# A change to a kernel

A Trainium2 kernel in raw Bass. Each change is traced through the code before it is run; then its result is given, and at the end why.

## The inputs

From the reference program:

~~~python
kernel_name = 'mk_prb_d4_jaxref_r8_6595e9'
~~~

The reference program's inputs, by name, type and shape:

~~~text
L0_attn_z: float32 [8, 256, 128]
L0_attn_wq: float32 [128, 64]
L0_attn_wk: float32 [128, 64]
L0_attn_wv: float32 [128, 64]
L0_attn_fcq_w: float32 [64, 1024]
L0_attn_fcq_b: float32 [1024]
L0_attn_fck_w: float32 [64, 1024]
L0_attn_fck_b: float32 [1024]
L0_attn_fcv_w: float32 [64, 1024]
L0_attn_fcv_b: float32 [1024]
L0_attn_fco_w: float32 [1024, 128]
L0_attn_fco_b: float32 [128]
L0_ffn_ln_g: float32 [128]
L0_ffn_ln_b: float32 [128]
L0_ffn_w_qkv_l: float32 [128, 1536]
L0_ffn_w_out_l: float32 [512, 128]
L0_ffn_null_q: float32 [128]
L0_ffn_rt_q: float32 [1, 128]
L0_ffn_rt_kv: float32 [1, 128]
L0_ffn_rms_g: float32 [128]
L0_ffn_w_q_h: float32 [128, 512]
L0_ffn_w_kv_h: float32 [128, 8, 128]
L0_ffn_null_kv: float32 [2, 8, 64]
L0_ffn_w_out_h: float32 [512, 128]
L1_attn_Wq: float32 [256, 128]
L1_attn_Wk: float32 [256, 128]
L1_attn_Wv: float32 [1024, 128]
L1_attn_Wk_enc: float32 [256, 128]
L1_attn_Wv_enc: float32 [1024, 128]
L1_attn_Wout: float32 [128, 1024]
L1_ffn_w_router: float32 [8, 128]
L1_ffn_w1: float32 [8, 128, 176]
L1_ffn_w2: float32 [8, 176, 128]
L1_ffn_w3: float32 [8, 128, 176]
L2_attn_w_qkv: float32 [384, 128]
L2_attn_w_proj: float32 [128, 128]
L2_attn_b_proj: float32 [128]
L2_ffn_Wr: float32 [128, 8]
L2_ffn_W1: float32 [8, 128, 512]
L2_ffn_W2: float32 [8, 512, 128]
L3_attn_W_in: float32 [512, 128]
L3_attn_conv_w: float32 [256, 1, 4]
L3_attn_conv_b: float32 [256]
L3_attn_W_x: float32 [33, 256]
L3_attn_A_log: float32 [256, 16]
L3_attn_D_param: float32 [256]
L3_attn_W_dt: float32 [256, 1]
L3_attn_b_dt: float32 [256]
L3_attn_W_out: float32 [128, 256]
L3_ffn_qweights: int32 [6, 128, 128]
L3_ffn_scales: float32 [6, 128, 8]
L3_ffn_biases: float32 [6, 128]
L3_ffn_lora_a: float32 [6, 32, 128]
L3_ffn_lora_b: float32 [6, 128, 32]
L3_ffn_ln_gamma: float32 [3, 128]
L3_ffn_ln_beta: float32 [3, 128]
~~~

## The kernel

This version passes the check below. Parts that the changes do not touch are left out, as marked.

~~~python
from contextlib import ExitStack, contextmanager
import numpy as np
import concourse.bass as bass
from concourse import mybir
F32 = mybir.dt.float32
I32 = mybir.dt.int32
BF16 = mybir.dt.bfloat16
ALU = mybir.AluOpType
ACT = mybir.ActivationFunctionType
AXX = mybir.AxisListType.X
BATCH, SEQ, DIM = 8, 256, 128
P = 128
TOKENS = BATCH * SEQ
TILES = TOKENS // P
SUB = SEQ // P
CHUNK = 512
CHUNKS = TOKENS // CHUNK
# ... lines 18 to 36 left out
L3_IN, L3_N, L3_CONV = 256, 16, 4
L3_DC = L3_IN // P
L3_R, L3_GROUP, L3_LIN = 32, 16, 6
PARTS, PART_ROWS = 3, 32
SPREAD_K = PARTS * PART_ROWS
# ... lines 42 to 45 left out
def signals(nc, *names):
    with ExitStack() as held:
        sems = {n: held.enter_context(nc.semaphore(n)) for n in names}
        yield Names(**sems)
        for s in sems.values():
            nc.sync.sem_clear(s)
        nc.all_engine_barrier()
# ... lines 53 to 63 left out
def layer_norm_stage(nc, k, loads=(), first=None):
    with signals(nc, "x_loaded", "weights_loaded", "dve_step", "moments_ready", "rstd_ready", "tile_normed", "group_turned", "group_saved") as s:
        with nc.Block() as block:
            @block.sync
            def _(sp):
                if first is not None:
                    sp.dma_start(k.x[:, :, :], first).then_inc(s.x_loaded, 16)
                    sp.dma_start(k.ident[:, :], k.dram["ident"]).then_inc(s.x_loaded, 16)
                for dst, src in loads:
                    sp.dma_start(dst, src).then_inc(s.weights_loaded, 16)
                if loads:
                    sp.wait_ge(s.weights_loaded, 16 * len(loads))
            @block.vector
            def _(dve):
                step = Steps(dve, s.dve_step)
                if first is not None:
                    dve.wait_ge(s.x_loaded, 32)
                for t in range(TILES):
                    step.add(nc.vector.bn_stats(k.stats[:, t, :], k.x[:, t, :]))
                step.wait()
                for t in range(TILES):
                    step.add(nc.vector.bn_aggr(k.moments[:, t, :], k.stats[:, t, :]))
                step.wait()
                step.add(nc.vector.tensor_scalar(k.rstd[:, :], k.moments[:, :, 1], LN_EPS, None, ALU.add))
                step.wait()
                nc.vector.reciprocal(k.rstd[:, :], k.rstd[:, :]).then_inc(s.moments_ready, 1)
                dve.wait_ge(s.rstd_ready, 1)
                for t in range(TILES):
                    nc.vector.tensor_scalar(k.xn[:, t, :], k.x[:, t, :], k.moments[:, t, 0:1], k.rstd[:, t:t + 1],
                                            ALU.subtract, ALU.mult).then_inc(s.tile_normed, 1)
            @block.tensor
            def _(pe):
                if first is not None:
                    pe.wait_ge(s.x_loaded, 32)
                for g in range(CHUNKS):
                    pe.wait_ge(s.tile_normed, CT * (g + 1))
                    if g >= 2:
                        pe.wait_ge(s.group_saved, g - 1)
                    for j in range(CT):
                        last = nc.tensor.transpose(bank(k, g % 2)[:, P * j:P * (j + 1)], k.xn[:, CT * g + j, :], k.ident[:, :])
                    last.then_inc(s.group_turned, 1)
            @block.scalar
            def _(act):
                act.wait_ge(s.moments_ready, 1)
                nc.scalar.activation(k.rstd[:, :], k.rstd[:, :], ACT.Sqrt).then_inc(s.rstd_ready, 1)
                for g in range(CHUNKS):
                    act.wait_ge(s.group_turned, g + 1)
                    nc.scalar.activation(k.xnT[:, CHUNK * g:CHUNK * (g + 1)], bank(k, g % 2)[:, :], ACT.Copy).then_inc(s.group_saved, 1)
def layer0_prepare_stage(nc, k, w):
    with signals(nc, "dve_step", "moments_ready", "factors_ready", "light_normed", "rms_normed", "turned", "saved", "logits_made", "logits_saved", "route_dve", "route_act",
                 "fused_made", "fused_saved", "nullw_made", "act_step", "pool_step", "scaled", "values_turned", "values_saved",
                 "folded", "folded_saved", "bias_made", "bias_summed", "bias_added", "mask_cast", "null_weighted") as s:
        with nc.Block() as block:
# ... lines 117 to 172 left out
            def _(act):
# ... lines 174 to 191 left out
                nc.scalar.activation(w.null_out[0:8, :], bank(k, 4)[0:8, 0:P], ACT.Copy).then_inc(s.act_step, 1)
                nc.scalar.activation(w.qkbias[:, 0, :], w.qkbias[:, 0, :], ACT.Copy, scale=HD ** -0.5).then_inc(s.act_step, 1)
                nc.scalar.preload_act_table_set("natural_log_exp_and_others")
                for i in range(1, DESCENTS - BATCH * DESCENTS_PER_SEQ):
# ... lines 196 to 200 left out
            def _(pool):
                nc.gpsimd.memset(w.null_out[:, :], 0.0).then_inc(s.pool_step, 1)
                nc.gpsimd.memset(k.null_probsT[:, :], 0.0).then_inc(s.pool_step, 1)
                for weights in (w.qkv_l, w.qkv_h):
                    nc.gpsimd.tensor_scalar(weights[:, 0, :], weights[:, 0, :], HD ** -0.5, None, ALU.mult).then_inc(s.scaled, 1)
                nc.gpsimd.tensor_copy(k.window_rows[:, :], k.window_f32[:, 0:P]).then_inc(s.mask_cast, 1)
                nc.gpsimd.tensor_copy(k.window_cols[:, :], k.window_f32[:, P:P + 2 * SEQ]).then_inc(s.mask_cast, 1)
                pool.wait_ge(s.bias_summed, 1)
                nc.gpsimd.tensor_tensor(k.x[:, :, :], k.x[:, :, :], w.obias[:, :].unsqueeze(1).to_broadcast([P, TILES, P]), ALU.add)\
                    .then_inc(s.bias_added, 1)
            @block.tensor
            def _(pe):
# ... lines 213 to 223 left out
                for b in range(BATCH):
                    last = nc.tensor.matmul(bank(k, 7)[0:16, 0:SEQ], w.route_tokens[:, b, :], k.xnT[:, SEQ * b:SEQ * (b + 1)],
                                            start=(b == 0), stop=(b == BATCH - 1))
# ... lines 227 to 230 left out
                for o in range(PAIRS):
                    last = nc.tensor.matmul(bank(k, 6)[:, 0:P], w.vbias[:, o:o + 1].to_broadcast([P, P]), w.wo[:, o, :],
# ... lines 233 to 260 left out
SEQS = BATCH
def pair_jobs(ffn):
    before, early, late = [], [[] for _ in range(SEQS * PAIRS + 4)], [[] for _ in range(SEQS * PAIRS + 4)]
# ... lines 264 to 273 left out
def pair_attention_stage(nc, k, b, c):
    ffn = c.kind == "l0ffn"
# ... lines 276 to 278 left out
    before, early, late = pair_jobs(ffn)
# ... lines 280 to 285 left out
        what, _, i = job
# ... lines 287 to 301 left out
    with signals(nc, "x_copied", "job_made", "act_saved_job", "dve_saved_job", "scores_ready", "negmax_ready", "key_max_ready", "probs_ready", "null_args",
# ... lines 303 to 308 left out
        with nc.Block() as block:
            @block.gpsimd
            def _(pool):
                def copy_inputs(q):
                    if q >= 2:
                        wait_made(pool, last_input_job(q - 2))
                    cols = slice(q * SEQ, (q + 1) * SEQ)
                    for i, src in enumerate((c.w.xlT, c.w.xrT) if ffn else (k.xnT,)):
                        nc.gpsimd.tensor_copy(k.xb[:, q % 2, i, :], src[:, cols]).then_inc(s.x_copied, 1)
                copy_inputs(0)
                copy_inputs(1)
                for q in range(SEQS):
                    if q + 2 < SEQS:
                        copy_inputs(q + 2)
# ... lines 323 to 421 left out
            def _(act):
                def do(job):
# ... lines 424 to 427 left out
                    if what == "values":
                        n = SUB * q + i // 2
                        ins = nc.scalar.activation(k.values[:, q % 2, i // 2, CHUNK:2 * CHUNK], jb[:, :], ACT.Copy, scale=k.route_w[:, 2, n:n + 1])
                    else:
                        ins = nc.scalar.activation(k.null_probsT[0:8, :], jb[0:8, 0:SEQ], ACT.Copy)
# ... lines 433 to 445 left out
                def save_turned(u):
                    if u >= PAIR_TBUF:
                        act.wait_ge(s.values_weighed, u - PAIR_TBUF + 1)
                    for j in range(2):
                        act.wait_ge(s.turned, 2 * u + j + 1)
                        nc.scalar.activation(k.probsT[:, 2 * (u % PAIR_TBUF) + j, :, :].rearrange("p a n -> p (a n)"), k.psum[TA + j][:, :], ACT.Copy)\
                            .then_inc(s.turned_saved, 1)
                def save_out(u):
                    act.wait_ge(s.values_weighed, u + 1)
                    nc.scalar.activation(k.outT[:, u // PAIRS % 2, u % PAIRS, :], k.psum[OB][:, 0:SEQ], ACT.Copy).then_inc(s.out_saved, 1)
# ... lines 456 to 580 left out
def route_stage(nc, k, w):
    with signals(nc, "dve_step", "scored", "exped", "weighted", "sent", "spread", "turned", "cols_saved") as s:
        with nc.Block() as block:
            @block.vector
            def _(dve):
# ... lines 586 to 598 left out
                for b in range(BATCH):
# ... lines 600 to 617 left out
                step.add(nc.vector.tensor_tensor(selected.rearrange("p (b t) -> p b t", t=SUB), selected.rearrange("p (b t) -> p b t", t=SUB),
                                                 by_token[:, 0:BATCH, :], ALU.mult))
                step.add(nc.vector.tensor_copy(k.route_w[:, 2, :].rearrange("p (b t) -> p b t", t=SUB), by_token[:, BATCH:2 * BATCH, :]))
            @block.scalar
            def _(act):
                act.wait_ge(s.scored, 1)
                nc.scalar.activation(k.route_exp[:, :], k.logits[:, :], ACT.Exp).then_inc(s.exped, 1)
            @block.sync
            def _(sp):
                sp.wait_ge(s.scored, 1)
                sp.dma_start(k.scratch, k.logits[0:BATCH, :]).then_inc(s.sent, 16)
                sp.wait_ge(s.sent, 16)
                sp.dma_start(w.scores_all[:, :, :].rearrange("p b n -> p (b n)"),
                             k.scratch.rearrange("b n -> (b n)").partition_broadcast(P)).then_inc(s.spread, 16)
            @block.tensor
            def _(pe):
                pe.wait_ge(s.scored, 1)
                for t in range(SUB):
                    nc.tensor.transpose(k.psum[0][:, 16 * t:16 * (t + 1)], k.logits[:, P * t:P * (t + 1)], k.ident[0:16, 0:16])
                pe.wait_ge(s.weighted, 1)
                for t in range(SUB):
                    last = nc.tensor.transpose(k.psum[0][:, 16 * (SUB + t):16 * (SUB + t + 1)], k.route_arg[:, P * t:P * (t + 1)],
                                               k.ident[0:16, 0:16])
                last.then_inc(s.turned, 1)
def narrow_jobs():
    pre, early, late = [[[] for _ in range(QUADS * BATCH + 9)] for _ in range(3)]
    before = [("straight", 0, 0), ("swapped", 0, 0), ("straight", 0, 1), ("swapped", 0, 1)]
    for q in range(BATCH):
# ... lines 646 to 653 left out
    for q in range(1, BATCH + 3):
        early[QUADS * q].append(("values_output", q, 0))
    return before, pre, early, late
def narrow_attention_stage(nc, k, w):
    N = QUADS * BATCH
# ... lines 659 to 661 left out
    before, pre, early, late = narrow_jobs()
    order = before + [job for g in steps for job in pre[g] + early[g] + late[g]]
    number = {job: i for i, job in enumerate(order)}
    uses = [(kind, g - after) for g in steps for kind, after in (("scores", 0), ("turned", T_AFTER)) if 0 <= g - after < N]
# ... lines 666 to 679 left out
    with signals(nc, "job_made", "job_saved", "query_ready", "sum_ready", "keys_ready", "scores_ready", "max_taken",
# ... lines 681 to 685 left out
        with nc.Block() as block:
            @block.gpsimd
            def _(pool):
                nc.gpsimd.memset(k.row_max[:, :, :, :, :], 0.0).then_inc(s.ones_set, 1)
                nc.gpsimd.memset(w.padded_values[:, :, :, :, L2_D:L2_D + 1], 1.0).then_inc(s.ones_set, 1)
                for m in range(2 * BATCH):
                    q, i = m // 2, m % 2
                    if m == 2:
                        nc.gpsimd.tensor_tensor(k.x[:, :, :], k.x[:, :, :], w.obias[:, :].unsqueeze(1).to_broadcast([P, TILES, P]), ALU.add)\
                            .then_inc(s.bias_added, 1)
                    wait_saved(pool, ("swapped", q, i))
                    if q >= 2:
                        pool.wait_ge(s.scores_ready, QUADS * (q - 1))
                        wait_saved(pool, ("max_turn", q - 2, 0))
                    nc.gpsimd.tensor_tensor(k.query[:, q % 2, i, :], k.rot_a[:, m % 2, 0, :], k.rot_b[:, m % 2, 0, :], ALU.add).then_inc(s.query_ready, 1)
                    nc.gpsimd.tensor_tensor(k.key_sum[:, m % 2, :], k.rot_a[:, m % 2, 1, :], k.rot_b[:, m % 2, 1, :], ALU.add).then_inc(s.sum_ready, 1)
                    if q >= 3:
                        pool.wait_ge(s.turned_ready, QUADS * (q - 2))
                    pool.wait_ge(s.sum_ready, m + 1)
                    for one in range(2):
                        nc.gpsimd.tensor_scalar(k.masked_keys[:, q % 3, 2 * i + one, :], k.key_sum[:, m % 2, :], w.head_rows[:, one:one + 1],
                                                w.head_rows[:, 2 + one:3 + one], ALU.mult, ALU.add).then_inc(s.keys_ready, 1)
            @block.tensor
            def _(pe):
                def do(job):
# ... lines 711 to 733 left out
                    else:
                        if q <= BATCH:
# ... lines 736 to 743 left out
                def wait_banks(use):
                    n = use_of[use]
                    for back, half in ((1, 0), (2, 1)):
                        if n >= back:
                            kind, g = uses[n - back]
                            pe.wait_ge(s.max_taken if kind == "scores" else s.probs_ready, 2 * g + half + 1)
# ... lines 750 to 800 left out
            def _(act):
# ... lines 802 to 808 left out
                def save_out(g):
# ... lines 810 to 813 left out
                    nc.scalar.activation(k.outT[:, q % 2, n, :], k.psum[OB][:, 0:SEQ], ACT.Copy).then_inc(s.out_saved, 1)
# ... lines 815 to 822 left out
            def _(dve):
                def do(job):
# ... lines 825 to 839 left out
                    elif what == "out_turn":
# ... lines 841 to 846 left out
                        ins = nc.vector.tensor_tensor(k.mix[:, i, :].rearrange("p (g j d) -> p g j d", g=QUADS, d=L2_D), turned[:, :, :, 0:L2_D],
                                                      k.quad_recip[:, i, :, :].unsqueeze(3).to_broadcast([P, QUADS, 4, L2_D]), ALU.mult)
                    elif what == "y_turn":
                        ins = nc.vector.tensor_copy(k.yT[:, 0, :], jb[:, 0:SEQ])
                    else:
                        if q <= BATCH:
# ... lines 853 to 883 left out
def taylor_jobs():
    N = QUADS * BATCH
    slots = [[[] for _ in range(N + 4)] for _ in range(3)]
    first = [("query_keys", 0, 0), ("enc_keys", 0, 0), ("query_keys", 0, 1)]
    for q in range(BATCH):
# ... lines 889 to 900 left out
def taylor_attention_stage(nc, k, w):
    N = QUADS * BATCH
# ... lines 903 to 907 left out
    before, slots = taylor_jobs()
# ... lines 909 to 921 left out
    with signals(nc, "job_made", "act_saved_job", "dve_saved_job", "scores_ready", "squared", "kernel_ready", "weighed", "product_saved", "norm_ready", "recip_ready",
# ... lines 923 to 927 left out
        with nc.Block() as block:
            @block.gpsimd
            def _(pool):
                low, high = slice(0, L1_ENC), slice(L1_ENC, P)
                nc.gpsimd.memset(w.values1[:, :, :, :, HD:V1], 1.0).then_inc(s.background, 1)
                for n, (rows, cols, value) in enumerate(((low, slice(HD, V1), 1.0), (high, slice(V1 + HD, 2 * V1), 1.0), (low, slice(V1, 2 * V1), 0.0),
                                                         (high, slice(0, V1), 0.0))):
                    pool.wait_ge(s.background, n + 1)
                    nc.gpsimd.memset(w.v_enc[rows, :, :, cols], value).then_inc(s.background, 1)
# ... lines 937 to 1027 left out
            def _(act):
                def do(job):
# ... lines 1030 to 1034 left out
                    if what == "values":
# ... lines 1036 to 1038 left out
                        ins = nc.scalar.activation(w.values1[:, q % 2, t, PAIRS * half:PAIRS * (half + 1), 0:HD], jb[:, :].rearrange("p (h d) -> p h d", d=HD),
                                                   ACT.Copy)
                    elif what == "enc_values":
                        nc.scalar.activation(w.v_enc[0:L1_ENC, q % 2, :, 0:HD], jb[0:L1_ENC, :].rearrange("p (o d) -> p o d", d=HD), ACT.Copy)
                        ins = nc.scalar.activation(w.v_enc[L1_ENC:P, q % 2, :, V1:V1 + HD], jb[L1_ENC:P, :].rearrange("p (o d) -> p o d", d=HD), ACT.Copy)
                    else:
                        if q >= 2 and i == 0:
                            wait_made(act, ("output", q - 2, 0))
                        ins = nc.scalar.activation(k.outT[:, q % 2, 2 * i:2 * i + 2, :].rearrange("p o n -> p (o n)"), jb[:, :], ACT.Copy)
# ... lines 1048 to 1056 left out
                def save_product(g, c):
# ... lines 1058 to 1061 left out
                    nc.scalar.activation(w.product[:, c, :], ob[:, 0:4 * V1], ACT.Copy).then_inc(s.product_saved, 1)
# ... lines 1063 to 1073 left out
            def _(dve):
# ... lines 1075 to 1094 left out
                def finish_kernel(g):
                    for c in range(2):
                        dve.wait_ge(s.squared, 3 * g + c + 1)
                        A = w.kernel[:, g % 2, 2 * c:2 * c + 2, :]
                        nc.vector.scalar_tensor_tensor(A, A, 1.0, w.causal[:, :].unsqueeze(1).to_broadcast([P, 2, WIDE]), ALU.add, ALU.mult)\
# ... lines 1100 to 1103 left out
                def normalise(g, c):
# ... lines 1105 to 1113 left out
                    nc.vector.tensor_tensor(w.y[:, g % 2, c, :, :].rearrange("p t (j d) -> p t j d", j=2), parts[:, :, :, 0:HD],
                                            w.recip[:, n % 2, :, :].unsqueeze(3).to_broadcast([P, SUB, 2, HD]), ALU.mult).then_inc(s.normed, 1)
# ... lines 1116 to 1130 left out
def gate_stage(nc, k, w_router, renormalise, zeros=(), picks=None):
    E = 8
    with signals(nc, "logits_made", "centred", "exped", "dve_step", "gated", "turned", "saved", "picks_made", "pool_step") as s:
        with nc.Block() as block:
            @block.gpsimd
            def _(pool):
                nc.gpsimd.memset(k.gate_split[:, :, :, :], 0.0).then_inc(s.pool_step, 1)
                for z in zeros:
                    nc.gpsimd.memset(z, 0.0)
                if picks is not None:
                    nc.gpsimd.tensor_copy(picks[0], picks[1])
            @block.tensor
            def _(pe):
                for t in range(TILES):
                    last = nc.tensor.matmul(k.psum[0][:, E * t:E * (t + 1)], k.xnT[:, P * t:P * (t + 1)], w_router, start=True, stop=True)
                last.then_inc(s.logits_made, 1)
                pe.wait_ge(s.gated, 1)
                for g in range(CHUNKS):
                    for j in range(CT):
                        last = nc.tensor.transpose(k.psum[1 + g][0:SPREAD_K, P * j:P * (j + 1)],
                                                   k.gate_split[:, CT * g + j, :, :].rearrange("p a e -> p (a e)"), k.ident[:, :])
                    last.then_inc(s.turned, 1)
            @block.scalar
            def _(act):
                act.wait_ge(s.centred, 1)
                nc.scalar.activation(k.gate[:, :, :], k.gate[:, :, :], ACT.Exp).then_inc(s.exped, 1)
                for g in range(CHUNKS):
                    act.wait_ge(s.turned, g + 1)
                    nc.scalar.activation(k.row_parts[:, CHUNK * g:CHUNK * (g + 1)], k.psum[1 + g][0:SPREAD_K, :], ACT.Copy).then_inc(s.saved, 1)
            @block.vector
            def _(dve):
                step = Steps(dve, s.dve_step)
                logits = k.psum[0][:, 0:E * TILES].rearrange("p (t e) -> p t e", e=E)
                per_tile = k.gate_sum[:, :].unsqueeze(2).to_broadcast([P, TILES, E])
# ... lines 1165 to 1176 left out
                for j in range(E):
                    rival = k.gate[:, :, j:j + 1]
                    if j > 0:
                        step.add(nc.vector.tensor_tensor(k.gate_cmp[:, j, :, 0:j], rival.to_broadcast([P, TILES, j]), k.gate[:, :, 0:j], ALU.is_gt))
                    if j < E - 1:
                        step.add(nc.vector.tensor_tensor(k.gate_cmp[:, j, :, j + 1:E], rival.to_broadcast([P, TILES, E - 1 - j]),
# ... lines 1183 to 1217 left out
def swiglu_experts_stage(nc, k, c, w):
    HB = 3
    with signals(nc, "up_ready", "silu_ready", "product_ready", "hidden_ready", "down_done", "y_made", "y_saved", "y_turned", "x_added") as s:
        with nc.Block() as block:
            @block.tensor
            def _(pe):
                xs, gs = k.xnT[:, bass.ds(c * CHUNK, CHUNK)], k.row_parts[:, bass.ds(c * CHUNK, CHUNK)]
                for i in range(L1_HC + 1):
                    if i < L1_HC:
                        if i >= 2:
                            pe.wait_ge(s.hidden_ready, i - 1)
                        cols = slice(P * i, P * (i + 1))
                        nc.tensor.matmul(k.psum[i % 2][:, :], w.w1[:, cols], xs, start=True, stop=True)
                        nc.tensor.matmul(k.psum[2 + i % 2][:, :], w.w3[:, cols], xs, start=True, stop=True)
                        nc.tensor.matmul(k.psum[4 + i % 2][:, :], w.expert_of[:, cols], gs, start=True, stop=True).then_inc(s.up_ready, 1)
                    if i >= 1:
                        pe.wait_ge(s.hidden_ready, i)
                        last = nc.tensor.matmul(k.psum[6][:, :], w.w2[:, i - 1, :], w.hidden[:, (i - 1) % HB, :], start=(i == 1),
                                                stop=(i == L1_HC))
                        last.then_inc(s.down_done, 1)
                finish_chunk_pe(nc, k, pe, s)
            @block.scalar
            def _(act):
                for i in range(L1_HC):
                    act.wait_ge(s.up_ready, i + 1)
                    if i >= 2:
                        act.wait_ge(s.product_ready, i - 1)
                    nc.scalar.activation(w.silu[:, i % 2, :], k.psum[i % 2][:, :], ACT.Silu).then_inc(s.silu_ready, 1)
                act.wait_ge(s.down_done, L1_HC)
                nc.scalar.activation(k.y_chunk[:, :], k.psum[6][:, :], ACT.Copy).then_inc(s.y_saved, 1)
            @block.vector
            def _(dve):
                for i in range(L1_HC):
                    dve.wait_ge(s.silu_ready, i + 1)
                    if i >= HB:
                        dve.wait_ge(s.down_done, i - HB + 1)
                    hid = w.hidden[:, i % HB, :]
                    nc.vector.tensor_tensor(hid, w.silu[:, i % 2, :], k.psum[2 + i % 2][:, :], ALU.mult).then_inc(s.product_ready, 1)
                    dve.wait_ge(s.product_ready, i + 1)
                    nc.vector.tensor_tensor(hid, hid, k.psum[4 + i % 2][:, :], ALU.mult).then_inc(s.hidden_ready, 1)
                finish_chunk_dve(nc, k, dve, s, c)
def relu_experts_stage(nc, k, c, w):
    HB, UB, STEPS = 3, 4, L2_E * L2_FC
    with signals(nc, "gate_made", "gate_saved", "up_ready", "hidden_ready", "down_done", "y_saved", "y_turned", "x_added") as s:
        with nc.Block() as block:
            @block.tensor
            def _(pe):
                xs, gs = k.xnT[:, bass.ds(c * CHUNK, CHUNK)], k.row_parts[:, bass.ds(c * CHUNK, CHUNK)]
                def spread(e):
                    if e >= 2:
                        pe.wait_ge(s.gate_saved, e - 1)
                    nc.tensor.matmul(k.psum[4 + e % 2][:, :], k.pick_row[0:SPREAD_K, e:e + 1].to_broadcast([SPREAD_K, P]), gs, start=True, stop=True)\
                        .then_inc(s.gate_made, 1)
                spread(0)
                for i in range(STEPS + 2):
                    if i < STEPS:
# ... lines 1274 to 1278 left out
                    if i >= 2:
                        j = i - 2
                        pe.wait_ge(s.hidden_ready, j + 1)
                        nc.tensor.matmul(k.psum[6][:, :], w.w2[:, j, :], w.hidden[:, j % HB, :], start=(j == 0), stop=(j == STEPS - 1))\
# ... lines 1283 to 1285 left out
            def _(act):
                for e in range(L2_E):
                    act.wait_ge(s.gate_made, e + 1)
                    if e >= 2:
                        act.wait_ge(s.hidden_ready, L2_FC * (e - 1))
                    nc.scalar.activation(w.gate_all[:, e % 2, :], k.psum[4 + e % 2][:, :], ACT.Copy).then_inc(s.gate_saved, 1)
                act.wait_ge(s.down_done, STEPS)
                nc.scalar.activation(k.y_chunk[:, :], k.psum[6][:, :], ACT.Copy).then_inc(s.y_saved, 1)
            @block.vector
            def _(dve):
                for i in range(STEPS):
                    dve.wait_ge(s.up_ready, i + 1)
                    dve.wait_ge(s.gate_saved, i // L2_FC + 1)
                    if i >= HB:
                        dve.wait_ge(s.down_done, i - HB + 1)
                    nc.vector.scalar_tensor_tensor(w.hidden[:, i % HB, :], k.psum[i % UB][:, :], 0.0, w.gate_all[:, i // L2_FC % 2, :],
                                                   ALU.max, ALU.mult).then_inc(s.hidden_ready, 1)
                finish_chunk_dve(nc, k, dve, s, c)
L3_RING = 4
# ... lines 1305 to 1314 stand in the diff
                nc.gpsimd.memset(w.projT[:, :], 0.0).then_inc(s.cleared, 1)
                nc.gpsimd.memset(w.decay[:, :, :, 0:1], 0.0).then_inc(s.cleared, 1)
            @block.tensor
            def _(pe):
                n = 0
                for m in range(2 * L3_DC):
                    for g in range(CHUNKS):
# ... lines 1322 to 1335 left out
                pe.wait_ge(s.linear_saved, 2)
                for g in range(CHUNKS):
                    for m in range(L3_DC):
                        last = nc.tensor.matmul(k.psum[g][0:SPREAD_K + 1, :], w.w_x[:, m, :], w.xs[:, m, CHUNK * g:CHUNK * (g + 1)],
                                                start=(m == 0), stop=(m == L3_DC - 1))
                    last.then_inc(s.proj_made, 1)
                for t in range(TILES):
                    for m in range(L3_DC):
                        last = nc.tensor.matmul(k.psum[7][:, L3_N * t:L3_N * (t + 1)], w.xs[:, m, P * t:P * (t + 1)], w.w_x[:, m, 0:L3_N],
                                                start=(m == 0), stop=(m == L3_DC - 1))
                last.then_inc(s.b_made, 1)
                pe.wait_ge(s.proj_saved, CHUNKS)
                for m in range(L3_DC):
                    if m == 1:
                        pe.wait_ge(s.parts_cut, CHUNKS)
                    for g in range(CHUNKS):
                        if m == 0 and g == CHUNKS - 1:
                            pe.wait_ge(s.b_saved, 1)
                        last = nc.tensor.matmul(k.psum[4 * (1 - m) + g][:, :], w.w_dt[:, m, :], w.projT[:, CHUNK * g:CHUNK * (g + 1)], start=True, stop=True)
                    last.then_inc(s.dt_made, 1)
            @block.scalar
            def _(act):
                n = 0
                for m in range(2 * L3_DC):
                    for g in range(CHUNKS):
                        act.wait_ge(s.in_made, n + 1)
                        seqs = slice(2 * g, 2 * g + 2)
                        if m < L3_DC:
                            last = nc.scalar.activation(w.padded[:, m, seqs, L3_CONV - 1:], k.psum[n % 4][:, :].rearrange("p (b n) -> p b n", b=2), ACT.Copy)
# ... lines 1365 to 1372 left out
                for i in range(2):
                    width = (4, 2)[i]
                    nc.scalar.activation(w.linearT[:, 4 * i:4 * i + width, :].rearrange("p l n -> p (l n)"), k.psum[6 + i][:, 0:P * width], ACT.Copy)\
                        .then_inc(s.linear_saved, 1)
                act.wait_ge(s.cleared, 2)
                for g in range(CHUNKS):
                    act.wait_ge(s.proj_made, g + 1)
                    nc.scalar.activation(w.projT[0:SPREAD_K + 1, CHUNK * g:CHUNK * (g + 1)], k.psum[g][0:SPREAD_K + 1, :], ACT.Copy)\
                        .then_inc(s.proj_saved, 1)
                    nc.scalar.activation(k.row_parts[:, CHUNK * g:CHUNK * (g + 1)], k.psum[g][0:SPREAD_K, :], ACT.Copy).then_inc(s.parts_cut, 1)
                act.wait_ge(s.rest_left, 1)
                for part in (second, third):
                    nc.scalar.activation(k.row_parts[part, :], rest[part, :], ACT.Copy).then_inc(s.parts_cut, 1)
# ... lines 1386 to 1394 left out
            def _(dve):
# ... lines 1396 to 1399 left out
                step.add(nc.vector.tensor_tensor(grouped, grouped, w.scales[:, :].unsqueeze(2).to_broadcast([P, L3_LIN * P // L3_GROUP, L3_GROUP]),
# ... lines 1401 to 1408 left out
                for m in range(L3_DC):
                    dve.wait_ge(s.in_saved, CHUNKS * (m + 1))
                    out = w.xs[:, m, :].rearrange("p (b n) -> p b n", b=BATCH)
# ... lines 1412 to 1419 left out
                dve.wait_ge(s.b_made, 1)
                nc.vector.tensor_copy(w.b_cols[:, :, :].rearrange("p t n -> p (t n)"), k.psum[7][:, 0:L3_N * TILES]).then_inc(s.b_saved, 1)
                dve.wait_ge(s.parts_cut, CHUNKS)
                nc.vector.tensor_tensor(rest, w.projT[0:SPREAD_K, :], k.row_parts[:, :], ALU.subtract).then_inc(s.rest_left, 1)
# ... lines 1424 to 1430 left out
                nc.vector.tensor_tensor(k.row_parts[third, :], rest[third, :], k.row_parts[third, :], ALU.subtract)
# ... lines 1432 to 1440 left out
def dve_units(u):
    return sum(turns_weighted_by_dve(i) for i in range(u))
def pool_units(u):
    return u - dve_units(u)
def ssm_scan_stage(nc, k, w):
    STEPS = CHUNKS * L3_N
    UNITS = STEPS * L3_DC
# ... lines 1448 to 1458 stand in the diff
                    if q == 0:
                        pass
                    elif q >= 2:
                        pe.wait_ge(s.x_added, q - 1)
                    for j in range(CT):
                        for m in range(L3_DC):
                            at = L3_DC * j + m
                            last = nc.tensor.transpose(k.psum[acc(q, at // 4)][:, P * (at % 4):P * (at % 4 + 1)],
                                                       w.xdt[:, m, CHUNK * q + P * j:CHUNK * q + P * (j + 1)], k.ident[:, :])
                    last.then_inc(s.inputs_turned, 1)
                def turn_parts(r):
                    pe.wait_ge(s.parts_scaled, CT * (r + 1))
                    for m in range(L3_DC):
                        u = L3_DC * r + m
                        if u >= PARTS_RING:
                            pe.wait_ge(s.scanned, u - PARTS_RING + 1)
# ... lines 1475 to 1486 stand in the diff
                        pe.wait_ge(s.inputs_saved, q + 1)
                    for m in range(L3_DC):
                        u = L3_DC * r + m
                        if turns_weighted_by_dve(u):
                            pe.wait_ge(s.dve_weighted, dve_units(u + 1))
                        else:
                            pe.wait_ge(s.pool_weighted, pool_units(u + 1))
                        nc.tensor.matmul(k.psum[acc(q, m)][:, :], k.ident[:, :], w.weighted[:, u % RING, :],
                                         start=(n == 0), stop=(n == L3_N - 1)).then_inc(s.summed, 1)
                def project(q):
                    pe.wait_ge(s.y_ready, L3_DC * (q + 1))
                    for j in range(CT):
                        for m in range(L3_DC):
                            last = nc.tensor.matmul(k.psum[acc(q, 0)][:, P * j:P * (j + 1)], w.gated[:, m, P * j:P * (j + 1)], w.w_out[:, m, :],
                                                    start=(m == 0), stop=(m == L3_DC - 1))
                    last.then_inc(s.out_made, 1)
                turn_inputs(0)
# ... lines 1504 to 1510 stand in the diff
                        project(q - 1)
                    if n == TURN_AT and q + 1 < CHUNKS:
                        turn_inputs(q + 1)
                for r in range(STEPS - LATE, STEPS):
                    accumulate(r)
                project(CHUNKS - 1)
            @block.scalar
            def _(act):
                def save_inputs(q):
                    act.wait_ge(s.inputs_turned, q + 1)
                    if q >= 2:
                        act.wait_ge(s.parts_scaled, CT * L3_N * (q - 1))
                    nc.scalar.activation(w.xdtT[:, q % 2, :, :].rearrange("p j d -> p (j d)"), k.psum_all[:, CHUNK * acc(q, 0):CHUNK * (acc(q, 1) + 1)],
                                         ACT.Copy).then_inc(s.inputs_saved, 1)
                save_inputs(0)
                for r in range(STEPS):
                    q, n = r // L3_N, r % L3_N
                    if r >= 2:
                        act.wait_ge(s.parts_turned, L3_DC * (r - 1))
                    if n == 0:
                        act.wait_ge(s.inputs_saved, q + 1)
                    for j in range(CT):
                        nc.scalar.activation(w.parts[:, r % 2, j, :], w.xdtT[:, q % 2, j, :], ACT.Copy, scale=w.b_cols[:, CT * q + j, n:n + 1])\
                            .then_inc(s.parts_scaled, 1)
                    for m in range(L3_DC):
                        u = L3_DC * r + m
                        if u >= L3_RING:
                            act.wait_ge(s.scanned, u - L3_RING + 1)
# ... lines 1539 to 1551 stand in the diff
            def _(pool):
                for u in range(UNITS):
# ... lines 1554 to 1560 stand in the diff
                        .then_inc(s.pool_weighted, 1)
            @block.vector
            def _(dve):
                def scan(u):
                    dve.wait_ge(s.parts_turned, u + 1)
                    dve.wait_ge(s.decay_ready, u + 1)
                    if u >= RING:
                        if turns_weighted_by_dve(u - RING):
                            dve.wait_ge(s.dve_weighted, dve_units(u - RING + 1))
                        else:
                            dve.wait_ge(s.pool_weighted, pool_units(u - RING + 1))
                    nc.vector.tensor_tensor_scan(w.state[:, u % RING, :], w.decay[:, u % L3_RING, :, :].rearrange("p b n -> p (b n)"),
# ... lines 1573 to 1579 stand in the diff
                        .then_inc(s.dve_weighted, 1)
                def gate(q):
                    dve.wait_ge(s.summed, PER_Q * (q + 1))
                    if q >= 1:
                        dve.wait_ge(s.out_made, q)
                    for m in range(L3_DC):
                        cols = slice(CHUNK * q, CHUNK * (q + 1))
# ... lines 1587 to 1608 left out
def quantised_ffn_stage(nc, k, w):
    BLOCKS = L3_LIN // 2
    with signals(nc, "first_made", "first_biased", "dve_step", "moments_ready", "rstd_ready", "normed", "turned", "gelu_ready", "second_made",
                 "h_ready", "h_turned", "x_added") as s:
        with nc.Block() as block:
# ... lines 1614 to 1646 left out
            def _(act):
                n = 0
                for blk in range(BLOCKS):
                    act.wait_ge(s.moments_ready, blk + 1)
                    nc.scalar.activation(k.rstd[:, :], k.rstd[:, :], ACT.Sqrt).then_inc(s.rstd_ready, 1)
                    for g in range(CHUNKS):
                        act.wait_ge(s.turned, n + 1)
                        if n >= 2:
                            act.wait_ge(s.second_made, n - 1)
                        nc.scalar.activation(w.gelu[:, n % 2, :], k.psum[4 + n % 2][:, :], ACT.Gelu, scale=w.gamma[:, blk:blk + 1],
                                             bias=w.beta[:, blk:blk + 1]).then_inc(s.gelu_ready, 1)
                        n += 1
            @block.vector
            def _(dve):
                step = Steps(dve, s.dve_step)
                for blk in range(BLOCKS):
                    for g in range(CHUNKS):
# ... lines 1664 to 1666 left out
                        bias = w.bias_rows[:, blk, :].unsqueeze(1).to_broadcast([P, CT, P])
# ... lines 1668 to 1695 left out
def layer3(nc, k, d):
    with ExitStack() as held:
        def sb(name, shape, dt=F32):
            return held.enter_context(nc.sbuf_tensor(name, shape, dt))
        w = Names(
            w_in=sb("w_in", [P, 4 * P]), conv_w=sb("conv_w", [P, L3_DC, L3_CONV]), conv_b=sb("conv_b", [P, L3_DC]),
            w_x=sb("w_x", [P, L3_DC, SPREAD_K + 1]), a_neg=sb("a_neg", [P, L3_DC, L3_N]), d_skip=sb("d_skip", [P, L3_DC]),
# ... lines 1703 to 1706 left out
            xs=sb("xs", [P, L3_DC, TOKENS]), z=sb("z", [P, L3_DC, TOKENS]), dt=sb("dt", [P, L3_DC, TOKENS]), xdt=sb("xdt", [P, L3_DC, TOKENS]),
            projT=sb("projT", [P, TOKENS]), decay=sb("decay", [P, L3_RING, CHUNK // SEQ, SEQ]), b_cols=sb("b_cols", [P, TILES, L3_N]))
        loads = [(w.w_in[:, :], d["w_in3"]), (w.conv_w[:, :, :], d["conv_w"]), (w.conv_b[:, :], d["conv_b"]), (w.w_x[:, :, :], d["w_x"]),
# ... lines 1710 to 1712 left out
                 (w.bias_rows[:, :, :].rearrange("p l n -> p (l n)"), d["bias_rows"].partition_broadcast(P)), (w.bias_cols[:, :], d["bias_cols"])]
        layer_norm_stage(nc, k, loads)
        with nc.sbuf_tensor("padded", [P, L3_DC, BATCH, L3_CONV - 1 + SEQ], F32) as padded:
            w.padded = padded
            ssm_prepare_stage(nc, k, w)
        with ExitStack() as scan:
            def sc(name, shape):
                return scan.enter_context(nc.sbuf_tensor(name, shape, F32))
            w.c_all, w.weighted, w.state = sc("c_all", [P, 3, CHUNK]), sc("weighted", [P, 6, CHUNK]), sc("state", [P, 6, CHUNK])
            w.parts, w.xdtT, w.gated = sc("parts", [P, 2, CT, L3_IN]), sc("xdtT", [P, 2, CT, L3_IN]), sc("gated", [P, L3_DC, CHUNK])
            ssm_scan_stage(nc, k, w)
        with ExitStack() as ffn:
            w.y = k.xn
            w.hT = ffn.enter_context(nc.sbuf_tensor("hT", [P, TOKENS], F32))
            w.gelu = ffn.enter_context(nc.sbuf_tensor("gelu", [P, 2, CHUNK], F32))
            quantised_ffn_stage(nc, k, w)
def layer0(nc, k, d):
    with ExitStack() as held:
        def sb(name, shape):
            return held.enter_context(nc.sbuf_tensor(name, shape, F32))
        w = Names(
# ... lines 1734 to 1738 left out
            route_tokens=sb("route_tokens", [P, BATCH, 16]), xlT=sb("xlT", [P, TOKENS]), xrT=sb("xrT", [P, TOKENS]),
            null_out=sb("null_out", [P, P]), earlier=k.gate_cmp[:, 0:4, :, :].rearrange("p j t e -> p (j t e)").rearrange("p (t n) -> p t n", t=SUB), compare=k.masked_scores[:, :, :, :].rearrange("p i t n -> p (i t) n"),
            scores_all=k.probs[:, 0:4, :, :].rearrange("p i t n -> p (i t) n"))
        loads = [(w.cols[:, :], d["cols"]), (w.inT[:, :, :], d["inT"]), (w.fc[:, :, :], d["fc"]), (w.qkbias[:, :, :], d["qkbias"]),
                 (w.vbias[:, :], d["vbias"]), (w.obias[:, :], d["obias0"].partition_broadcast(P)), (w.wv[:, :], d["wv0"]),
                 (w.wo[:, :, :], d["wo0"]), (w.qkv_l[:, :, :], d["qkv_l"]), (w.qkv_h[:, :, :], d["qkv_h"]), (w.wo_l[:, :, :], d["wo_l"]),
                 (w.wo_h[:, :, :], d["wo_h"]), (w.null_row, d["null_k"].partition_broadcast(P)), (w.null_v[:, :, :], d["null_v"]),
                 (w.null_q[:, :], d["null_q"].partition_broadcast(P)), (w.route_tokens[:, :, :], d["route_tokens"]), (k.logk[:, :], d["logk"]),
# ... lines 1747 to 1750 left out
        main = Names(
            kind="l0", w=w, wq=lambda p: w.fused[:, 0, P * p:P * (p + 1)], wk=lambda p: w.fused[:, 1, P * p:P * (p + 1)],
# ... lines 1753 to 1757 left out
        routed = Names(
            kind="l0ffn", w=w, wq=lambda p: of(p, 0), wk=lambda p: of(p, 1), wv=lambda half: (w.qkv_h if half else w.qkv_l)[:, 2, :],
            value=lambda q, h, kt: k.values[:, q % 2, kt, HD * h:HD * (h + 1)], wo=lambda o: (w.wo_l if o < 4 else w.wo_h)[:, o % 4, :])
        pair_attention_stage(nc, k, 0, routed)
def layer1(nc, k, d):
    with ExitStack() as held:
        def sb(name, shape):
            return held.enter_context(nc.sbuf_tensor(name, shape, F32))
        w = Names(
# ... lines 1767 to 1769 left out
            expert_of=held.enter_context(nc.sbuf_tensor("expert_of", [SPREAD_K, L1_E * L1_H], BF16)), causal=sb("causal", [P, SEQ + P]),
# ... lines 1771 to 1778 left out
        expert_of = k.probs[:, :, :, :].rearrange("p i t n -> p (i t n)")[0:SPREAD_K, 0:L1_E * L1_H]
# ... lines 1780 to 1788 left out
def layer2(nc, k, d):
    with ExitStack() as held:
# ... lines 1791 to 1796 left out
        pick_row = k.probs[:, 0, 0, 0:PART_ROWS]
        loads = [(pick_row, d["pick_row"]), (w.w_rot[:, :, :], d["w_rot"]), (w.w_v[:, :], d["w_v2"]), (w.wo[:, :], d["wo2"]), (w.obias[:, :], d["obias2"].partition_broadcast(P)), (w.head_rows[:, :], d["head_rows"]),
                 (w.router[:, :], d["router2"]), (w.w1[:, :], d["w1_2"]), (w.w2[:, :, :], d["w2_2"])]
        layer_norm_stage(nc, k, loads)
        gate_stage(nc, k, w.router[:, :], True, zeros=(w.padded_values[:, :, :, :, :],), picks=(k.pick_row[:, :], pick_row))
# ... lines 1802 to 1804 left out
def store_stage(nc, k, out):
    with signals(nc, "stored") as s:
        with nc.Block() as block:
            @block.sync
            def _(sp):
                sp.dma_start(out, k.x[:, :, :]).then_inc(s.stored, 16)
                sp.wait_ge(s.stored, 16)
def build(nc, d, out, layers=4):
    with ExitStack() as held:
# ... lines 1814 to 1820 stand in the diff
            logits=sb("logits", [16, SEQ]), logit_max=sb("logit_max", [16, 1]), neg_a=sb("neg_a", [16, 1]), floor_m=sb("floor_m", [16, 1]),
            logk=sb("logk", [16, 1]), route_arg=sb("route_arg", [16, SEQ]), route_exp=sb("route_exp", [16, SEQ]),
            route_sum=sb("route_sum", [16, 1]), route_log=sb("route_log", [16, 1]), route_cols=sb("route_cols", [P, 2, SUB, 16]),
            rank=sb("rank", [P, 2, TILES]), route_w=sb("route_w", [P, 3, TILES]), route_b=sb("route_b", [P, 3, SEQS * SUB]),
            window_rows=sb("window_rows", [P, P], BF16), window_cols=sb("window_cols", [P, SUB * SEQ], BF16), head16=sb("head16", [P, 2]),
            rot_cos=sb("rot_cos", [P, 2, SEQ]), rot_sin=sb("rot_sin", [P, 2, SEQ]),
            row_parts=sb("row_parts", [SPREAD_K, TOKENS], BF16), pick_row=sb("pick_row", [P, PART_ROWS], BF16),
            gate_rounded=sb("gate_rounded", [P, TILES, 8], BF16), gate=sb("gate", [P, TILES, 8]), gate_sum=sb("gate_sum", [P, TILES]),
            gate_rank=sb("gate_rank", [P, TILES, 8]), gate_cmp=sb("gate_cmp", [P, 8, TILES, 8]), y_chunk=sb("y_chunk", [P, CHUNK]))
        k.psum = [k.psum_all[:, CHUNK * i:CHUNK * (i + 1)] for i in range(8)]
        k.banks = k.psum_all[:, :].rearrange("p (b n) -> p b n", n=CHUNK)
        with ExitStack() as attn:
# ... lines 1833 to 1836 left out
            k.gate_split = k.keys[:, 0:TILES * SPREAD_K // SEQ, :].rearrange("p h n -> p (h n)")\
# ... lines 1838 to 1877 left out
def lay_out(i):
# ... lines 1879 to 1903 left out
    rt = z((P, BATCH, 16), f)
    for b in range(BATCH):
        rt[:, b, b] = i["L0_ffn_rt_q"][0]
        rt[:, b, BATCH + b] = i["L0_ffn_rt_kv"][0]
    a["route_tokens"] = rt
    a["logk"] = np.log(np.array([[KQ]] * BATCH + [[KKV]] * BATCH, f))
# ... lines 1910 to 1936 left out
    a["expert_of"] = (np.arange(L1_E * L1_H)[None, :] // L1_H == r[:SPREAD_K, None] % PART_ROWS).astype(f)
    a["pick_row"] = (np.arange(PART_ROWS)[None, :] == r[:, None] % PART_ROWS).astype(f)
# ... lines 1939 to 1959 left out
    a["w_x"] = np.concatenate([w_x[:, :, :2 * L3_N]] * PARTS + [w_x[:, :, 2 * L3_N:]], 2)
    a["a_log"] = rows_first(i["L3_attn_A_log"], L3_DC)
    w_dt = z((P, L3_DC, P), f)
    w_dt[SPREAD_K] = i["L3_attn_W_dt"].reshape(L3_DC, P)
# ... lines 1964 to 1975 left out
def kernel(**inputs):
# ... lines 1977 to 1980 left out
    d = {n: nc.dram_tensor(n + "_dram", v.shape, mybir.dt.from_np(v.dtype), kind="ExternalInput").ap() for n, v in arrays.items()}
    d["x"] = d["x"].rearrange("b (s p) n -> p (b s) n", p=P)
    out = nc.dram_tensor("out_dram", (BATCH, SEQ, DIM), F32, kind="ExternalOutput").ap()
# ... lines 1984 to 1986 left out
~~~

## The check

Each version is built for the chip and then run in the instruction-level simulator with its race detector on. The run must end, and the outputs must be finite and agree with the reference within bounds. A version can fail by a data race, a semaphore race, a deadlock, NaN or inf, wrong values, a read of memory that it has not written, or a refusal by the build. The simulator fills memory that was never written with NaN and refuses most reads of bytes that still belong to an earlier tile. The race detector takes semaphore waits and drains, with what follows from them, as order. Queue order serves between TensorE's matmuls and transposes, except in the row-tile case below; on another engine it does not order a compute instruction's write after an earlier compute instruction's read, whatever the distance. It also counts as data races, when nothing orders them, two engines on one PSUM bank and 32-partition quadrant, reads included; two matmuls from different row tiles of one tiling mode into one bank and quadrant; and two Pool instructions in which different Q7 cores both read or both write the same 16 partitions, the cores being counted from each operand's start partition. A wait on an engine's compute instruction covers its earlier compute instructions. Most reads of SBUF or PSUM bytes last written under another tensor's name are refused, padding included.

## Change 1, to the kernel above

~~~diff
--- before.py
+++ after.py
@@ -1305,10 +1305,15 @@
 def ssm_prepare_stage(nc, k, w):
     with signals(nc, "cleared", "in_made", "in_saved", "x_saved", "conv_made", "ssm_ready", "proj_made", "proj_saved", "dt_made", "dt_biased",
                  "dt_folded", "dt_exped", "dt_logged", "decay_exped", "dve_step", "parts_cut", "rest_left", "conv_step", "lora_made", "linear_made", "linear_turned",
-                 "linear_saved", "b_made", "b_saved") as s:
+                 "linear_saved", "b_made", "b_saved", "c_stored") as s:
         rest = w.padded[:, :, :, :].rearrange("p m b n -> p (m b n)")[0:SPREAD_K, 0:TOKENS]
         second, third = slice(PART_ROWS, 2 * PART_ROWS), slice(2 * PART_ROWS, SPREAD_K)
         with nc.Block() as block:
+            @block.sync
+            def _(sp):
+                sp.wait_ge(s.proj_saved, CHUNKS)
+                sp.dma_start(k.c_rows, w.projT[L3_N:2 * L3_N, :]).then_inc(s.c_stored, 16)
+                sp.wait_ge(s.c_stored, 16)
             @block.gpsimd
             def _(pool):
                 nc.gpsimd.memset(w.padded[:, :, :, 0:L3_CONV - 1], 0.0).then_inc(s.cleared, 1)
@@ -1448,11 +1453,22 @@
     RING, PARTS_RING, C_RING, LATE = 6, 3, 3, 2
     PER_Q = L3_N * L3_DC
     TURN_AT, GATE_AT, OUT_AT, ADD_AT = 10, 6, 5, 18
-    with signals(nc, "inputs_turned", "inputs_saved", "parts_scaled", "parts_turned", "c_spread", "c_saved", "decay_ready", "scanned", "pool_weighted",
+    with signals(nc, "inputs_turned", "inputs_saved", "parts_scaled", "parts_turned", "c_loaded_0", "c_loaded_1", "c_loaded_2", "decay_ready", "scanned", "pool_weighted",
                  "dve_weighted", "summed", "skipped", "y_ready", "out_made", "x_added") as s:
+        c_loaded = (s.c_loaded_0, s.c_loaded_1, s.c_loaded_2)
         def acc(q, m):
             return 4 + 2 * (q % 2) + m
         with nc.Block() as block:
+            @block.sync
+            def _(sp):
+                for r in range(STEPS):
+                    q, n = r // L3_N, r % L3_N
+                    if r >= C_RING:
+                        done = L3_DC * (r - C_RING + 1)
+                        sp.wait_ge(s.pool_weighted, pool_units(done))
+                        if dve_units(done):
+                            sp.wait_ge(s.dve_weighted, dve_units(done))
+                    sp.dma_start(w.c_all[:, r % C_RING, :], k.c_rows[n, CHUNK * q:CHUNK * (q + 1)].partition_broadcast(P)).then_inc(c_loaded[r % C_RING], 16)
             @block.tensor
             def _(pe):
                 def turn_inputs(q):
@@ -1475,12 +1491,6 @@
                         for j in range(CT):
                             last = nc.tensor.transpose(k.psum[u % PARTS_RING][:, P * j:P * (j + 1)], w.parts[:, r % 2, j, P * m:P * (m + 1)], k.ident[:, :])
                         last.then_inc(s.parts_turned, 1)
-                def spread_c(r):
-                    q, n = r // L3_N, r % L3_N
-                    if r >= 1:
-                        pe.wait_ge(s.c_saved, r)
-                    nc.tensor.matmul(k.psum[3][:, :], k.pick_row[0:SPREAD_K, L3_N + n:L3_N + n + 1].to_broadcast([SPREAD_K, P]),
-                                     k.row_parts[:, CHUNK * q:CHUNK * (q + 1)], start=True, stop=True).then_inc(s.c_spread, 1)
                 def accumulate(r):
                     q, n = r // L3_N, r % L3_N
                     if n == 0:
@@ -1504,7 +1514,6 @@
                 for r in range(STEPS):
                     q, n = r // L3_N, r % L3_N
                     turn_parts(r)
-                    spread_c(r)
                     if r >= LATE:
                         accumulate(r - LATE)
                     if n == OUT_AT and q >= 1:
@@ -1539,13 +1548,6 @@
                         nc.scalar.activation(w.decay[:, u % L3_RING, :, 1:],
                                              w.dt[:, m, CHUNK * q:CHUNK * (q + 1)].rearrange("p (b n) -> p b n", n=SEQ)[:, :, 1:],
                                              ACT.Exp, scale=w.a_neg[:, m, n:n + 1]).then_inc(s.decay_ready, 1)
-                    act.wait_ge(s.c_spread, r + 1)
-                    if r >= C_RING:
-                        done = L3_DC * (r - C_RING + 1)
-                        act.wait_ge(s.pool_weighted, pool_units(done))
-                        if dve_units(done):
-                            act.wait_ge(s.dve_weighted, dve_units(done))
-                    nc.scalar.activation(w.c_all[:, r % C_RING, :], k.psum[3][:, :], ACT.Copy).then_inc(s.c_saved, 1)
                     if n == TURN_AT and q + 1 < CHUNKS:
                         save_inputs(q + 1)
             @block.gpsimd
@@ -1554,7 +1556,7 @@
                     if turns_weighted_by_dve(u):
                         continue
                     pool.wait_ge(s.scanned, u + 1)
-                    pool.wait_ge(s.c_saved, u // L3_DC + 1)
+                    pool.wait_ge(c_loaded[u // L3_DC % C_RING], 16 * (u // L3_DC // C_RING + 1))
                     if u >= RING:
                         pool.wait_ge(s.summed, u - RING + 1)
                     nc.gpsimd.tensor_tensor(w.weighted[:, u % RING, :], w.state[:, u % RING, :], w.c_all[:, u // L3_DC % C_RING, :], ALU.mult)\
@@ -1573,7 +1575,7 @@
                                                  k.psum[u % PARTS_RING][:, :], 0.0, ALU.mult, ALU.add).then_inc(s.scanned, 1)
                 def weigh(u):
                     dve.wait_ge(s.scanned, u + 1)
-                    dve.wait_ge(s.c_saved, u // L3_DC + 1)
+                    dve.wait_ge(c_loaded[u // L3_DC % C_RING], 16 * (u // L3_DC // C_RING + 1))
                     if u >= RING:
                         dve.wait_ge(s.summed, u - RING + 1)
                     nc.vector.tensor_tensor(w.weighted[:, u % RING, :], w.state[:, u % RING, :], w.c_all[:, u // L3_DC % C_RING, :], ALU.mult)\
@@ -1814,7 +1816,7 @@
         def sb(name, shape, dt=F32):
             return held.enter_context(nc.sbuf_tensor(name, shape, dt))
         k = Names(
-            dram=d, scratch=nc.dram_tensor("scratch", (BATCH, SEQ), F32, kind="Internal").ap(),
+            dram=d, c_rows=nc.dram_tensor("c_rows", (L3_N, TOKENS), F32, kind="Internal").ap(), scratch=nc.dram_tensor("scratch", (BATCH, SEQ), F32, kind="Internal").ap(),
             psum_all=held.enter_context(nc.psum_tensor("psum_all", [P, 8 * CHUNK], F32)),
             x=sb("x", [P, TILES, P]), xn=sb("xn", [P, TILES, P]), xnT=sb("xnT", [P, TOKENS]), ident=sb("ident", [P, P]),
             stats=sb("stats", [P, TILES, 6]), moments=sb("moments", [P, TILES, 2]), rstd=sb("rstd", [P, TILES]), rms=sb("rms", [P, TILES]),
~~~

### Trace

1. The diff, hunk by hunk.
 - `ssm_prepare_stage`: new semaphore `c_stored`. A new sync block waits `proj_saved` at 4, stores `w.projT[16:32, :]` to DRAM `k.c_rows`, and waits 16.
 - `ssm_scan_stage` head: `c_spread` and `c_saved` go and `c_loaded_0..2` come. A new sync block loads `w.c_all[:, r % 3, :]` for r = 0..63.
 - PE: `spread_c` (bank 3, `pick_row`, `row_parts`) goes, with its `pe.wait_ge(s.c_saved, r)`.
 - PE loop: the call to `spread_c` goes.
 - ACT: the copy of bank 3 into `c_all` goes, with three waits.
 - Pool and DVE: the wait on `c_saved` becomes a wait on `c_loaded[r % 3]` at 16·(r//3 + 1).
 - `build`: new DRAM tensor `c_rows` (16, 2048).

2. Do rows 16..31 hold the same C that the matmul selected? The old matmul picked column `L3_N+n` of `pick_row`, which is one where `r % PART_ROWS == 16+n`. It therefore summed rows 16+n, 48+n and 80+n of `row_parts`. `w_x` is `[w_x[:, :, :2 * L3_N]] * PARTS` plus one column, so projection rows 0..31 repeat three times. The visible lines build `row_parts` as a rounding of `projT` plus rounded remainders, so the sum approximates `projT` row 16+n. The new path carries the fp32 row itself. For r = 0 it takes row 0 of `c_rows`, columns 0:512. For r = 37, q = 2 and n = 5: row 5, columns 1024:1536. For r = 63: row 15, columns 1536:2048. These are the old indices, and the value is at least as accurate.

3. Is `projT` written before the store reads it? Pool does `memset(w.projT...)` as the second `cleared` increment, and ACT does `act.wait_ge(s.cleared, 2)`. Then four activations write `w.projT[0:SPREAD_K + 1, CHUNK * g:...]`, each with `.then_inc(s.proj_saved, 1)`. The value 4 is reached only after all 2048 columns of rows 16..31 are written, and through ACT's wait the memset is ordered too. The printed later accesses to `projT` (the `dt` matmuls and the DVE subtraction into `rest`) are reads; `rest` is a view of `padded`, not of `projT`. Some lines of the DVE and ACT tails are left out and no write there is assumed. The first half of the data path is ordered.

4. Shapes and legality. The store is [16, 2048] to (16, 2048), fp32 on both sides, SBUF to DRAM. The load source is a 1-D row of 512 with `partition_broadcast(P)`, so [128, 512] into a [128, 512] slot, the form that `scratch` already takes in `route_stage`. The Trainium skill's DMA page allows a source to repeat, and no cast is asked for, so HWDGE fits. SBUF and PSUM do not grow.

5. Can the load read `c_rows` before the store lands? The same page warns that two DMAs on one queue are not ordered and that the completion semaphore is what orders them. `sp.wait_ge(s.c_stored, 16)` stands between the store and everything the sync engine issues later, and the full 16 means that all data landed. The clear of `c_stored` on sync comes after that wait as well.

6. Is a `c_all` slot overwritten while it is being read? For r = 3, `done = 2 * (3 - 3 + 1) = 2`: sync waits for units 0 and 1 on both counters, through `pool_units(2)` and, if nonzero, `dve_units(2)`. Those are precisely the readers of slot 0 at r = 0. For r = 30, done = 56, which covers units 54 and 55, the readers at r = 27. For r = 63, done = 122, covering units 120 and 121, the readers at r = 60. Each counter is incremented by one engine, once per weighted unit in unit order. The write after read is closed.

7. Do two loads in flight share a semaphore? That is the case the DMA page warns of. Slot 0 takes loads r = 0, 3, ..., 63. Load 3 issues only after units 0 and 1 are weighted, and those waited `c_loaded_0 >= 16`. So load 0's whole count is in before load 3 can add anything. Counts at the consumers: r = 0 waits 16; r = 37 (slot 1) waits 16·13 = 208, being the thirteenth load of 1, 4, ..., 37; r = 61 waits 336, r = 62 waits 336 and r = 63 waits 352. Slot 0 has 22 loads, 22·16 = 352. No increment of another load can meet an earlier wait.

8. The end of the scan stage: sync never waits for its last loads, so could a clear overtake them? Units 122..127 belong to r = 61, 62 and 63, and whichever engine weighs each waits for the load's full count. PE then needs those products through `accumulate`, and the stage's output follows. The clear comes after the block closes, as for the other semaphores that DVE and Pool wait on. The ordering of the final increments thus passes through waits that really observe them.

9. Could the first loads hit memory still in use? `c_all` may reuse bytes of `padded`, and loads 0..2 have no wait inside the block. The previous stage ends with its block and `nc.all_engine_barrier()`, which holds sync as well; sync's first instruction of the scan follows it. Under its own name, each slot is wholly written by the load before its first read.

10. Which orders went with the removed blocks? PE lost `c_saved`, so each PE access must be ordered without it. `turn_parts` reads `parts` after `parts_scaled` at 4(r+1), and overwrites banks 0..2 after `scanned` at u - 2. `accumulate` waits for the weighted counters and, at n = 0, for `inputs_saved`. `turn_inputs` for q ≥ 2 waits `x_added`. ACT lost its waits on the weighted counters: its `parts` writes wait `parts_turned`, its `decay` writes wait `scanned` at u - 3, and `save_inputs` waits `inputs_turned` and `parts_scaled`. Neither engine touches `state` or `c_all` as a writer any more. Bank 3 simply has no visible user in the scan.

11. Can the ring deadlock? Load r needs the products of r - 3. Those need scans of r - 3, load r - 3, and `summed` at u - 5, which is at least two steps older. PE accumulates two steps late without waiting on sync. Every edge from a load leads to an older step, and r = 0..2 need nothing, so no cycle forms.

12. Weighing up. The riskiest new access is the reload of a `c_all` slot by DMA; the `pool_weighted` and `dve_weighted` waits with `done = L3_DC * (r - C_RING + 1)` close it, and one semaphore per slot closes the count. What remains open is a possible unseen later write to `projT`. The forecast is a pass.

Verdict before the run: it passes the check (chance of passing: 90 in 100).

### Result

The version passed the check.

## Why change 1 passed

A near version failed with a semaphore race:

~~~text
SemaphoreRace: Pool (I-18051) waits for semaphore $143 c_loaded >= 16, which can be met by SP (I-16244) (incremented it to 16) and also by SP (I-16246) (incremented it to 48): on hardware the wait may pass after either.
~~~

From that version to this one:

~~~diff
--- before.py
+++ after.py
@@ -1454,6 +1454,7 @@
     PER_Q = L3_N * L3_DC
     TURN_AT, GATE_AT, OUT_AT, ADD_AT = 10, 6, 5, 18
-    with signals(nc, "inputs_turned", "inputs_saved", "parts_scaled", "parts_turned", "c_loaded", "decay_ready", "scanned", "pool_weighted",
+    with signals(nc, "inputs_turned", "inputs_saved", "parts_scaled", "parts_turned", "c_loaded_0", "c_loaded_1", "c_loaded_2", "decay_ready", "scanned", "pool_weighted",
                  "dve_weighted", "summed", "skipped", "y_ready", "out_made", "x_added") as s:
+        c_loaded = (s.c_loaded_0, s.c_loaded_1, s.c_loaded_2)
         def acc(q, m):
             return 4 + 2 * (q % 2) + m
@@ -1468,5 +1469,5 @@
                         if dve_units(done):
                             sp.wait_ge(s.dve_weighted, dve_units(done))
-                    sp.dma_start(w.c_all[:, r % C_RING, :], k.c_rows[n, CHUNK * q:CHUNK * (q + 1)].partition_broadcast(P)).then_inc(s.c_loaded, 16)
+                    sp.dma_start(w.c_all[:, r % C_RING, :], k.c_rows[n, CHUNK * q:CHUNK * (q + 1)].partition_broadcast(P)).then_inc(c_loaded[r % C_RING], 16)
             @block.tensor
             def _(pe):
@@ -1556,5 +1557,5 @@
                         continue
                     pool.wait_ge(s.scanned, u + 1)
-                    pool.wait_ge(s.c_loaded, 16 * (u // L3_DC + 1))
+                    pool.wait_ge(c_loaded[u // L3_DC % C_RING], 16 * (u // L3_DC // C_RING + 1))
                     if u >= RING:
                         pool.wait_ge(s.summed, u - RING + 1)
@@ -1575,5 +1576,5 @@
                 def weigh(u):
                     dve.wait_ge(s.scanned, u + 1)
-                    dve.wait_ge(s.c_loaded, 16 * (u // L3_DC + 1))
+                    dve.wait_ge(c_loaded[u // L3_DC % C_RING], 16 * (u // L3_DC // C_RING + 1))
                     if u >= RING:
                         dve.wait_ge(s.summed, u - RING + 1)
~~~

The easiest place to break was the count on the `c_all` loads. The first three loads have no wait between them, since `if r >= C_RING` guards only later ones, so three DMAs are in flight together.

In the near version all of them did `.then_inc(s.c_loaded, 16)`, and Pool waited for `16 * (u // L3_DC + 1)`. The message says that a Pool wait for `c_loaded >= 16` can be met by I-16244 (to 16) and by I-16246 (to 48); these are likely the loads r = 0 and r = 2, whose instructions it does not name. Load 2's increments could pass the wait while slot 0 was still incomplete.

The passing version has `.then_inc(c_loaded[r % C_RING], 16)` and waits for `16 * (u // L3_DC // C_RING + 1)` on that slot's own semaphore. Load r + 3 goes out only after `sp.wait_ge(s.pool_weighted, pool_units(done))`, and the `dve_weighted` wait where it applies. The consumers counted there had already waited for load r's full count. So one semaphore never has two loads in flight.

The rule is in the message, and the Trainium skill's DMA page gives the chip's side: one semaphore per in-flight slot, because engines finish independently. A run of the near version on a chip: not run.

The trace in hindsight. Step 7 decided it: load 3 cannot issue before units 0 and 1 are weighted, and those waited for `c_loaded_0` at 16, so each count belongs to one load. Its figures recount correctly: 208 for r = 37, 336 for r = 61 and r = 62, 352 for r = 63, 22 loads on slot 0. Step 6's 2, 56 and 122 also hold.

Steps 8 and 9 rest on what closing the block orders, which is not printed. Step 3 and the closing doubt about `projT` rest on left-out lines. The pass settles all three for the simulator only.

To carry over. When on-chip copies are replaced by DMA loads into a ring, check that loads in flight together that are waited for one by one do not share a semaphore, and that a slot's next load is issued only after readers that waited for the previous load's full count.
